# Chunked decay attention with a ternary, top-k sparse feed-forward layer

A Trainium2 kernel in raw Bass, and a series of changes to it. Each change is traced through the code, then its result is given.

The preamble turns two weight matrices into ternary form in `hl`, transposes them by DMA into `wsynT` and `woutT`, and splits the query, key and value weights into high and low parts. Then `run_steps` drives every engine through a software pipeline over 32 tiles of 128 rows, with a middle part in `Fori` and the ends unrolled; in one step the tiles `a`, `b`, `t`, `u` and `d` stand at five different stages. TensorE forms projections, scores, state products and the feed-forward sums in PSUM banks, while ScalarE, VectorE and GpSimd evacuate, normalise, select the largest entries and update `state`. SP loads `x` into a ring of five slots, transposes activations and stores `o`. In the steps, order between engines comes from named semaphores, most of whose awaited counts are computed from the tile number by `wait`.

## The inputs

The reference program's inputs, by name, type and shape:

~~~text
L0_attn_x: float32 [4, 1024, 512]
L0_attn_Wq: float32 [512, 512]
L0_attn_Wk: float32 [512, 512]
L0_attn_Wv: float32 [512, 512]
L0_attn_Wo: float32 [512, 512]
L0_attn_rms_w: float32 [512]
L0_ffn_W_syn: float32 [2048, 512]
L0_ffn_b_syn: float32 [2048]
L0_ffn_W_out: float32 [512, 2048]
L0_ffn_b_out: float32 [512]
L0_ffn_gamma: float32 [512]
L0_ffn_beta: float32 [512]
~~~

## The kernel

This version passes the check below. Parts that the changes do not touch are left out, as marked.

~~~python
from contextlib import ExitStack
import concourse.bass as bass
from concourse import mybir
F32 = mybir.dt.float32
F16 = mybir.dt.float16
BF16 = mybir.dt.bfloat16
I32 = mybir.dt.int32
ALU = mybir.AluOpType
ACT = mybir.ActivationFunctionType
AX = mybir.AxisListType
PMAX = bass.bass_isa.ReduceOp.max
PADD = bass.bass_isa.ReduceOp.add
P = 128
E = 512
H, DH = 16, 32
HG = H // 4
N = 2048
KB = E // P
NB = N // P
TOPK = max(1, int(N * (1.0 - 0.9)))
NT = 32
CHUNKS = 8
RING = 5
XS = 256.0
LN_EPS = 1e-5
RANKS = 32
AIM = 19.5
SEGS = 16
SEG = N // SEGS
BIG = 3.0e38
FB = 3 + 2 * (TOPK // 8)
assert TOPK % 8 != 0
def build(nc, x, Wq, Wk, Wv, Wo, rms_w, W_syn, b_syn, W_out, b_out, gamma, beta,
          t_rot, t_dmask, t_qdec, t_kdec, t_rc, t_bd, t_keep, t_ident, t_iota, out):
    ctx = ExitStack()
    with ctx:
        def sb(name, shape, dt):
            return ctx.enter_context(nc.sbuf_tensor(name, shape, dt))[:]
        def pb(name):
            return ctx.enter_context(nc.psum_tensor(name, [P, 512], F32))[:]
        def sem(name):
            return ctx.enter_context(nc.semaphore(name))
# ... lines 43 to 65 left out
        BQ = area2[:, 0:2048].rearrange("p (g j c) -> p g j c", g=HG, j=4)
# ... lines 67 to 72 left out
        mask = sb("mask", [P, N], BF16)
        hl = sb("hl", [P, 2, N], F16)
        xr = sb("xr", [P, RING, E], F32)
        xn = sb("xn", [P, RING, E], F32)
# ... lines 77 to 82 left out
        y = sb("y", [P, E], F32)
        kvm = y
        kvs = sq.rearrange("p g c -> p (g c)")
        o = sb("o", [P, E], F32)
# ... lines 87 to 93 left out
        def col(name, n=1):
            k = names.setdefault(name, sum(m for m in widths.values()))
            widths.setdefault(name, n)
            return c[:, k:k + n]
# ... lines 98 to 100 left out
        veR, rstdR = col("veR"), col("rstdR")
        mhalf, half = col("mhalf"), col("half")
        nt0, nt1, pre, t2 = col("nt0"), col("nt1"), col("pre"), col("t2")
        s1, s2, clt, rank, val, m8, fail, thr = (col(k) for k in ("s1", "s2", "clt", "rank", "val", "m8", "fail", "thr"))
        ndh, off, vq = col("ndh"), col("off"), col("vq")
        gs, so, down = col("gs"), col("so"), col("down", 3)
        fb8 = col("fb8", 8)
        failint = sb("failint", [P, 1], I32)
        pc = sb("pc", [P, 64], F32)
        rmsw = sb("rmsw", [P, KB], F32)
        proj = [pb("proj0"), pb("proj1")]
        sring = [pb("sring0"), pb("sring1")]
        p_inter, p_av, p_ffn, p_wo = pb("p_inter"), pb("p_av"), pb("p_ffn"), pb("p_wo")
        S = {k: sem(k) for k in (
            "w_loaded0", "w_loaded1", "w_loaded2", "w_loaded3", "b_loaded", "t_loaded", "wo_loaded",
            "prep_act", "prep_dve", "prep_pool", "tern_done", "ternT0", "ternT1", "w_ready",
            "x_loaded0", "x_loaded1", "ln_stat", "rstd_ready", "r256_ready", "xn_ready", "xh_ready", "xl_ready", "xT_ready",
            "proj_done", "qkv_out", "z_out", "rot_step", "vd_ready", "beta_added", "xnb_ready",
            "qkT_done", "q_blocked", "kT_ready", "scores_done", "P_ready", "inter_done", "av_done",
            "inter_out", "aT_ready", "sq_ready", "kv_done", "ss_done", "veR_ready", "rstdR_ready", "wo_done", "att_added",
            "kvm_ready", "kvs_ready", "state_ready",
            "guess_step", "guess_ready", "sum1", "sum2", "nt_step", "count_done", "w_out", "seg_done", "top_step",
            "fail_ready", "fail_all", "general", "thr_ready", "h_ready", "hi_ready", "lo_ready", "hiT", "loT",
            "ffn_done", "y_ready", "yst", "rstdD_ready", "yg_ready", "out_ready", "out_stored", "seed", "passed")}
        block = ctx.enter_context(nc.Block())
        class Tile:
            def __init__(self, i, k):
                self.n = i * 2 + k
                self.par = k % 2
                self.half = i + k // 2
                self.known = isinstance(i, int)
        def wait(eng, name, tile, per, n):
            value = tile.n * per + n
            if tile.known and value <= 0:
                return
            eng.wait_ge(S[name], value)
        def apart(eng):
            eng.sem_inc(S["passed"], 1)
        def slot(ring, t):
            return ring[:, bass.ds(t.n % RING, 1), :].rearrange("p a n -> p (a n)") if not t.known else ring[:, t.n % RING, :]
        def run_steps(eng, step):
            for s in range(-2, 2):
                step(eng, s // 2, s % 2)
            with eng.Fori(1, NT // 2 - 1) as i:
                step(eng, i, 0)
                step(eng, i, 1)
            for s in range(NT - 2, NT + 2):
                step(eng, s // 2, s % 2)
        def stage(i, p, k):
            t = Tile(i, p + k)
            return t if not t.known or 0 <= t.n < NT else None
        @block.sync
        def _(sp):
            ws = W_syn.rearrange("(b p) d -> p b d", p=P)
            a1 = area1.rearrange("p (b d) -> p b d", d=E)
            a2 = area2.rearrange("p (m b d) -> p m b d", m=3, b=KB)
            for q in range(4):
                sp.dma_start(a1[:, 4 * q:4 * q + 4, :], ws[:, 4 * q:4 * q + 4, :]).then_inc(S[f"w_loaded{q}"], 16)
            for m, W in enumerate((Wq, Wk, Wv)):
                sp.dma_start(a2[:, m], W.rearrange("(b p) n -> p b n", p=P)).then_inc(S["t_loaded"], 16)
            for q in range(4):
                sp.wait_ge(S["tern_done"], q + 1)
                for b in range(4):
                    sp.dma_start_transpose(wsynT[:, :, (4 * q + b) * P:(4 * q + b + 1) * P],
                                           hl[:, q % 2, b * E:(b + 1) * E]).then_inc(S[f"ternT{q % 2}"], 16)
            wt = W_out.rearrange("(b p) n -> p b n", p=P)
            a1o = area1.rearrange("p (b n) -> p b n", n=N)
            for q in range(4):
                sp.dma_start(a1o[:, q, :], wt[:, q, :]).then_inc(S[f"w_loaded{q}"], 16)
            for q in range(4):
                sp.wait_ge(S["tern_done"], 4 + q + 1)
                sp.dma_start_transpose(woutT[:, :, q * P:(q + 1) * P], hl[:, q % 2, :]).then_inc(S[f"ternT{q % 2}"], 16)
            def step(sp, i, p):
                a, u, d = stage(i, p, 2), stage(i, p, -1), stage(i, p, -2)
                if a:
                    wait(sp, "out_ready", a, 1, -RING + 1)
                    apart(sp)
                    sp.dma_start(slot(xr, a), x[bass.ds(a.n * P, P), :] if not a.known else x[a.n * P:(a.n + 1) * P, :]
                                 ).then_inc(S[f"x_loaded{a.par}"], 16)
                if u:
                    wait(sp, "hi_ready", u, 1, 1)
                    apart(sp)
                    wait(sp, "ffn_done", u, 1, 0)
                    apart(sp)
                    sp.dma_start_transpose(hT[:, 0:NB, :], hl[:, 0, :]).then_inc(S["hiT"], 16)
                if a:
                    wait(sp, "xh_ready", a, 1, 1)
                    apart(sp)
                    wait(sp, "xl_ready", a, 1, 1)
                    apart(sp)
                    wait(sp, "proj_done", a, 7, -7)
                    apart(sp)
                    sp.dma_start_transpose(xT[:, a.par], xhl.rearrange("p a n -> p (a n)")).then_inc(S["xT_ready"], 16)
                if u:
                    wait(sp, "lo_ready", u, 1, 1)
                    apart(sp)
                    sp.dma_start_transpose(hT[:, NB:2 * NB, :], hl[:, 1, :]).then_inc(S["loT"], 16)
                if d:
                    wait(sp, "out_ready", d, 1, 1)
                    apart(sp)
                    sp.dma_start(out[bass.ds(d.n * P, P), :] if not d.known else out[d.n * P:(d.n + 1) * P, :], o
                                 ).then_inc(S["out_stored"], 16)
            run_steps(sp, step)
            sp.wait_ge(S["out_stored"], 16 * NT)
        @block.scalar
        def _(act):
            def load(dst, src, name):
                act.dma_start(dst, src).then_inc(S[name], 16)
# ... lines 209 to 218 left out
            load(rc, t_rc, "wo_loaded")
            load(bd, t_bd, "wo_loaded")
            load(keep, t_keep, "wo_loaded")
            load(ident, t_ident, "wo_loaded")
            load(iota, t_iota, "wo_loaded")
            for w in range(2):
                for q in range(4):
                    act.wait_ge(S[f"w_loaded{q}"], 16 * (w + 1))
                    if w or q:
                        act.wait_ge(S["prep_act"], 4 * w + q)
                    if w and not q:
                        act.wait_ge(S["tern_done"], 4)
                    nc.scalar.activation(mask, area1[:, q * N:(q + 1) * N], ACT.Abs,
                                         accum_out=pc[:, 4 * w + q:4 * w + q + 1]).then_inc(S["prep_act"], 1)
            for m in range(3):
                act.wait_ge(S["prep_dve"], 2 + m)
                nc.scalar.activation(wqkv[:, 0, :, m * E:(m + 1) * E],
                                     area2.rearrange("p (m b d) -> p m b d", m=3, b=KB)[:, m],
                                     ACT.Copy).then_inc(S["prep_act"], 1)
            def step(act, i, p):
                a, b, t, u = stage(i, p, 2), stage(i, p, 1), stage(i, p, 0), stage(i, p, -1)
                if t:
                    wait(act, "guess_ready", t, 1, 1)
                    wait(act, "z_out", t, 4, 4)
                    wait(act, "w_out", t, 1, 0)
                    nc.scalar.activation(mask, z[:, t.par, :], ACT.Sign, bias=nt0, accum_out=s1).then_inc(S["sum1"], 1)
                    wait(act, "nt_step", t, 5, 2)
                    nc.scalar.activation(mask, z[:, t.par, :], ACT.Sign, bias=nt1, accum_out=s2).then_inc(S["sum2"], 1)
                if u:
                    wait(act, "h_ready", u, 1, 1)
                    wait(act, "hiT", u, 16, 0)
                    nc.scalar.activation(hl[:, 0, :], masked, ACT.Copy).then_inc(S["hi_ready"], 1)
                if a:
                    wait(act, "xn_ready", a, 1, 1)
                    wait(act, "xT_ready", a, 16, 0)
                    nc.scalar.activation(xhl[:, 0, :], slot(xn, a), ACT.Copy).then_inc(S["xh_ready"], 1)
                if t:
                    wait(act, "qkT_done", t, 2, 1)
                    wait(act, "scores_done", t, 4, 0)
                    for j in range(4):
                        r = slice(32 * j, 32 * j + 32)
                        nc.scalar.activation(BQ[r, :, j, :], sring[0][r].rearrange("p (g c) -> p g c", g=HG),
                                             ACT.Copy).then_inc(S["q_blocked"], 1)
                    wait(act, "qkT_done", t, 2, 2)
                    nc.scalar.activation(kT.rearrange("p g c -> p (g c)"), sring[1], ACT.Copy).then_inc(S["kT_ready"], 1)
                if b:
                    for m in range(3):
                        wait(act, "proj_done", b, 7, m + 1)
                        if m == 0:
                            wait(act, "kv_done", b, 1, -1)
                            wait(act, "vd_ready", b, 1, -1)
                        dst = qk[:, b.par, m * E:(m + 1) * E] if m < 2 else v[:, b.par, :]
                        nc.scalar.activation(dst, proj[(b.par + m) % 2], ACT.Copy,
                                             scale=down[:, m:m + 1]).then_inc(S["qkv_out"], 1)
                if t:
                    wait(act, "state_ready", t, 1, 0)
                    wait(act, "aT_ready", t, 1, 1)
                    wait(act, "ss_done", t, 1, 0)
                    nc.scalar.activation(sq, aT, ACT.Square).then_inc(S["sq_ready"], 1)
            run_steps(act, step)
        @block.gpsimd
        def _(pool):
            nc.gpsimd.memset(mhalf, -0.5).then_inc(S["prep_pool"], 1)
            nc.gpsimd.memset(half, 0.5).then_inc(S["prep_pool"], 1)
            nc.gpsimd.memset(ones, 1.0).then_inc(S["prep_pool"], 1)
            nc.gpsimd.memset(state, 0.0).then_inc(S["prep_pool"], 1)
            pool.wait_ge(S["prep_dve"], 1)
            nc.gpsimd.partition_all_reduce(pc[:, 17:18], pc[:, 16:17], P, PADD).then_inc(S["prep_pool"], 1)
            pool.wait_ge(S["w_ready"], 1)
            nc.gpsimd.partition_all_reduce(pc[:, 27:30], pc[:, 24:27], P, PMAX).then_inc(S["prep_pool"], 1)
            pool.wait_ge(S["w_ready"], 2)
            nc.gpsimd.partition_all_reduce(pc[:, 19:20], pc[:, 18:19], P, PADD).then_inc(S["prep_pool"], 1)
            pool.wait_ge(S["wo_loaded"], 11 * 16)
            pool.wait_ge(S["prep_dve"], 8)
            nc.gpsimd.memset(BQ, 0.0).then_inc(S["prep_pool"], 1)
            def step(pool, i, p):
                a, b, t, u, d = (stage(i, p, k) for k in (2, 1, 0, -1, -2))
                if t:
                    wait(pool, "qkv_out", t, 3, 3)
                    wait(pool, "kv_done", t, 1, 0)
                    nc.gpsimd.tensor_tensor(vd.rearrange("p (h e) -> p h e", h=H),
                                            v[:, t.par, :].rearrange("p (h e) -> p h e", h=H),
                                            kdec.unsqueeze(2).to_broadcast([P, H, DH]), ALU.mult).then_inc(S["vd_ready"], 1)
                if u:
                    wait(pool, "veR_ready", u, 1, 1)
                    nc.gpsimd.tensor_tensor(rstdR, veR, mhalf, ALU.pow).then_inc(S["rstdR_ready"], 1)
                    wait(pool, "kvs_ready", u, 1, 1)
                    nc.gpsimd.tensor_tensor(state, kvs, kvm, ALU.add).then_inc(S["state_ready"], 1)
                if a:
                    wait(pool, "ln_stat", a, 3, 3)
                    nc.gpsimd.tensor_tensor(rstd, ve, mhalf, ALU.pow).then_inc(S["rstd_ready"], 1)
                if u:
                    wait(pool, "hi_ready", u, 1, 1)
                    wait(pool, "loT", u, 16, 0)
                    nc.gpsimd.tensor_tensor(hl[:, 1, :], masked, hl[:, 0, :], ALU.subtract).then_inc(S["lo_ready"], 1)
                if d:
                    wait(pool, "yst", d, 3, 3)
                    nc.gpsimd.tensor_tensor(rstdD, veD, mhalf, ALU.pow).then_inc(S["rstdD_ready"], 1)
                if t:
                    wait(pool, "count_done", t, 1, 1)
                    if u:
                        wait(pool, "lo_ready", u, 1, 1)
                    nc.gpsimd.tensor_tensor(masked, z[:, t.par, :], mask, ALU.mult).then_inc(S["w_out"], 1)
                if a:
                    wait(pool, "xh_ready", a, 1, 1)
                    apart(pool)
                    nc.gpsimd.tensor_tensor(xhl[:, 1, :], slot(xn, a), xhl[:, 0, :], ALU.subtract).then_inc(S["xl_ready"], 1)
                    wait(pool, "xl_ready", a, 1, 1)
                    apart(pool)
                    nc.gpsimd.tensor_tensor(slot(xn, a), slot(xn, a), boutx, ALU.add).then_inc(S["xnb_ready"], 1)
                    apart(pool)
                    nc.gpsimd.tensor_tensor(slot(xr, a), slot(xr, a), bet, ALU.add).then_inc(S["beta_added"], 1)
                if b:
                    wait(pool, "qkv_out", b, 3, 2)
                    ch = b.n % CHUNKS
                    trig = (rot[:, bass.ds(ch, 1)].rearrange("p a f e -> p (a f) e") if not b.known else rot[:, ch])
                    q4 = qk[:, b.par, :].rearrange("p (h a e) -> p h a e", a=2, e=16)
                    r4 = rt.rearrange("p (h a e) -> p h a e", a=2, e=8)
                    cos = trig[:, 0, :].unsqueeze(1).unsqueeze(1).to_broadcast([P, 2 * H, 2, 8])
                    for a_ in range(2):
                        sn = trig[:, 1 + a_, :].unsqueeze(1).to_broadcast([P, 2 * H, 8])
                        apart(pool)
                        nc.gpsimd.tensor_tensor(r4[:, :, a_], q4[:, :, 1 - a_, 0:8], sn,
                                                ALU.mult).then_inc(S["rot_step"], 1)
                    wait(pool, "rot_step", b, 4, 2)
                    apart(pool)
                    nc.gpsimd.tensor_tensor(q4[:, :, :, 0:8], q4[:, :, :, 0:8], cos, ALU.mult).then_inc(S["rot_step"], 1)
                    wait(pool, "rot_step", b, 4, 3)
                    nc.gpsimd.tensor_tensor(q4[:, :, :, 0:8], q4[:, :, :, 0:8], r4, ALU.add).then_inc(S["rot_step"], 1)
                if t:
                    wait(pool, "fail_ready", t, 1, 1)
                    apart(pool)
                    nc.gpsimd.partition_all_reduce(failint, fail, P, PMAX).then_inc(S["fail_all"], 1)
            run_steps(pool, step)
        @block.tensor
        def _(pe):
            pe.wait_ge(S["prep_dve"], 8)
            pe.wait_ge(S["prep_pool"], 8)
            for q in range(2):
                pe.wait_ge(S[f"ternT{q}"], 160)
            def step(pe, i, p):
                b, t, u, d = (stage(i, p, k) for k in (1, 0, -1, -2))
                def projection(n):
                    wait(pe, "xT_ready", b, 16, 16)
                    if n < 2:
                        wait(pe, "z_out", b, 4, n - 1)
                    elif n < 5:
                        wait(pe, "qkv_out", b, 3, n - 1)
                    else:
                        wait(pe, "z_out", b, 4, n - 4)
                    if n < 3:
                        pairs = [(k + KB * l, wqkv[:, w, k, n * E:(n + 1) * E]) for k in range(KB)
                                 for l, w in ((0, 0), (0, 1), (1, 0))]
                    else:
                        pairs = [(k, wsynT[:, k % KB, (n - 3) * 512:(n - 2) * 512]) for k in range(2 * KB)]
                    bank = proj[(b.par + n) % 2]
                    for m, (k, w) in enumerate(pairs):
                        last = nc.tensor.matmul(bank, xT[:, b.par, k, :], w, start=m == 0, stop=m == len(pairs) - 1)
                    last.then_inc(S["proj_done"], 1)
                def scores(g):
                    wait(pe, "q_blocked", t, 4, 4)
                    wait(pe, "kT_ready", t, 1, 1)
                    if g >= 2:
                        wait(pe, "P_ready", t, 4, g - 1)
                    nc.tensor.matmul(sring[g % 2], kT[:, g, :], BQ[:, g].rearrange("p j c -> p (j c)"),
                                     start=True, stop=True).then_inc(S["scores_done"], 1)
                def values(g):
                    wait(pe, "P_ready", t, 4, g + 1)
                    if g == 0:
                        wait(pe, "aT_ready", t, 1, 0)
                    for j in range(4):
                        h = 4 * g + j
                        last = nc.tensor.matmul(p_av[32 * j:32 * j + 32, g * P:(g + 1) * P],
                                                v[:, t.par, h * DH:(h + 1) * DH], Pr[:, g % 2, j, :],
                                                start=True, stop=True)
                    last.then_inc(S["av_done"], 1)
                if d:
                    wait(pe, "hiT", d, 16, 16)
                    wait(pe, "y_ready", d, 1, 0)
                    for k in range(2 * NB):
                        if k == NB:
                            wait(pe, "loT", d, 16, 16)
                        last = nc.tensor.matmul(p_ffn, hT[:, k, :], woutT[:, k % NB, :], start=k == 0,
                                                stop=k == 2 * NB - 1)
                    last.then_inc(S["ffn_done"], 1)
                if t:
                    wait(pe, "rot_step", t, 4, 4)
                    if t.known:
                        pe.wait_ge(S["wo_loaded"], 11 * 16)
                    for m in range(2):
                        if m == 0:
                            wait(pe, "kvm_ready", t, 1, 0)
                        else:
                            wait(pe, "veR_ready", t, 1, 0)
                        for g in range(HG):
                            last = nc.tensor.transpose(sring[m][:, g * P:(g + 1) * P],
# ... lines 415 to 419 left out
                if t:
                    wait(pe, "q_blocked", t, 4, 4)
                    wait(pe, "state_ready", t, 1, 0)
                    wait(pe, "inter_out", t, 1, 0)
                    for g in range(HG):
                        for j in range(4):
# ... lines 426 to 445 left out
                if t:
                    wait(pe, "vd_ready", t, 1, 1)
                    wait(pe, "P_ready", t, 4, 3)
                    for g in range(HG):
                        last = nc.tensor.matmul(sring[0][:, g * P:(g + 1) * P],
                                                qk[:, t.par, E + g * P:E + (g + 1) * P],
                                                vd[:, g * P:(g + 1) * P], start=True, stop=True)
# ... lines 453 to 455 left out
                if t:
                    wait(pe, "sq_ready", t, 1, 1)
                    wait(pe, "P_ready", t, 4, 4)
                    for g in range(HG):
                        last = nc.tensor.matmul(sring[1][:, 0:1], sq[:, g, :], ones, start=g == 0, stop=g == HG - 1)
                    last.then_inc(S["ss_done"], 1)
                    wait(pe, "att_added", t, 1, 0)
                    for g in range(HG):
                        last = nc.tensor.matmul(p_wo, aT[:, g, :], wo[:, g, :], start=g == 0, stop=g == HG - 1)
                    last.then_inc(S["wo_done"], 1)
            run_steps(pe, step)
        @block.vector
        def _(dve):
            done = [0]
            def then(ins):
                done[0] += 1
                ins.then_inc(S["seed"], 1)
                dve.wait_ge(S["seed"], done[0])
            def pow2(dst, src):
                then(nc.vector.tensor_scalar(dst.bitcast(I32), src.bitcast(I32), 0x7F800000, None, ALU.bitwise_and))
            def ternary(w, q, lo, hi):
                src = area1[:, q * N:(q + 1) * N]
                n = 4 * w + q
                if n >= 2:
                    dve.wait_ge(S[f"ternT{q % 2}"], 64 * (n // 2) if n < 6 else 144)
                then(nc.vector.tensor_scalar(mask, src, lo, None, ALU.is_lt))
                nc.vector.scalar_tensor_tensor(hl[:, q % 2, :], src, hi, mask, ALU.is_gt,
                                               ALU.subtract).then_inc(S["tern_done"], 1)
                dve.wait_ge(S["tern_done"], n + 1)
            dve.wait_ge(S["prep_act"], 4)
            nc.vector.reduce_sum(pc[:, 16:17], pc[:, 0:4], AX.X).then_inc(S["prep_dve"], 1)
            dve.wait_ge(S["prep_pool"], 5)
            scale_syn = pc[:, 20:21]
            then(nc.vector.tensor_scalar(scale_syn, pc[:, 17:18], 1.0 / (N * E), None, ALU.mult))
            then(nc.vector.tensor_scalar(pc[:, 21:22], scale_syn, 1e-8, 0.5, ALU.add, ALU.mult))
            then(nc.vector.tensor_scalar(pc[:, 22:23], pc[:, 21:22], -1.0, None, ALU.mult))
            for q in range(4):
                ternary(0, q, pc[:, 22:23], pc[:, 21:22])
            a2 = area2.rearrange("p (m n) -> p m n", m=3)
            dve.wait_ge(S["t_loaded"], 48)
            then(nc.vector.tensor_reduce(pc[:, 24:27], a2, AX.X, ALU.max))
            then(nc.vector.tensor_reduce(pc[:, 30:33], a2, AX.X, ALU.min))
            then(nc.vector.tensor_scalar(pc[:, 30:33], pc[:, 30:33], -1.0, None, ALU.mult))
            nc.vector.tensor_tensor(pc[:, 24:27], pc[:, 24:27], pc[:, 30:33], ALU.max).then_inc(S["w_ready"], 1)
            dve.wait_ge(S["prep_pool"], 6)
            then(nc.vector.tensor_scalar(pc[:, 27:30], pc[:, 27:30], 1e-30, None, ALU.max))
            pow2(pc[:, 33:36], pc[:, 27:30])
# ... lines 503 to 505 left out
            for m in range(3):
                nc.vector.tensor_scalar(a2[:, m], a2[:, m], pc[:, 36 + m:37 + m], None, ALU.mult).then_inc(S["prep_dve"], 1)
            for m in range(3):
                dve.wait_ge(S["prep_act"], 8 + m + 1)
                dve.wait_ge(S["prep_dve"], 2 + m)
                w4 = area2.rearrange("p (m b d) -> p m b d", m=3, b=KB)[:, m]
                nc.vector.tensor_tensor(wqkv[:, 1, :, m * E:(m + 1) * E], w4, wqkv[:, 0, :, m * E:(m + 1) * E],
                                        ALU.subtract).then_inc(S["prep_dve"], 1)
            dve.wait_ge(S["b_loaded"], 64)
            then(nc.vector.tensor_reduce(pc[:, 40:41], gb, AX.X, ALU.max))
# ... lines 516 to 527 left out
            for k in range(KB):
                then(nc.vector.tensor_scalar(wo[:, k, :], wo[:, k, :], rmsw[:, k:k + 1], None, ALU.mult))
            dve.wait_ge(S["prep_act"], 8)
            nc.vector.reduce_sum(pc[:, 18:19], pc[:, 4:8], AX.X).then_inc(S["w_ready"], 1)
            dve.wait_ge(S["prep_pool"], 7)
            then(nc.vector.tensor_scalar(pc[:, 45:46], pc[:, 19:20], 1.0 / (N * E), None, ALU.mult))
            then(nc.vector.tensor_scalar(pc[:, 46:47], pc[:, 45:46], 1e-8, 0.5, ALU.add, ALU.mult))
            then(nc.vector.tensor_scalar(pc[:, 47:48], pc[:, 46:47], -1.0, None, ALU.mult))
            then(nc.vector.scalar_tensor_tensor(so, pc[:, 45:46], XS / 16384.0, pc[:, 43:44], ALU.mult, ALU.mult))
            for q in range(4):
                ternary(1, q, pc[:, 47:48], pc[:, 46:47])
            nc.vector.tensor_scalar(pc[:, 48:49], pc[:, 47:48], 0.0, None, ALU.mult).then_inc(S["prep_dve"], 1)
            def step(dve, i, p):
                a, b, t, u, d = (stage(i, p, k) for k in (2, 1, 0, -1, -2))
                def probs(g):
                    wait(dve, "scores_done", t, 4, g + 1)
                    wait(dve, "av_done", t, 4, g - 1)
                    nc.vector.tensor_tensor(Pr[:, g % 2], sring[g % 2].rearrange("p (j c) -> p j c", j=4),
                                            dmask[:, 4 * g:4 * g + 4, :], ALU.mult).then_inc(S["P_ready"], 1)
                def z_chunk(n):
                    wait(dve, "proj_done", b, 7, 4 + n)
                    if n == 0:
                        wait(dve, "h_ready", b, 1, -1)
                    nc.vector.scalar_tensor_tensor(z[:, b.par, n * 512:(n + 1) * 512], proj[(b.par + 3 + n) % 2], gs,
                                                   gb[:, n * 512:(n + 1) * 512], ALU.mult, ALU.add).then_inc(S["z_out"], 1)
                def segments(k):
                    wait(dve, "w_out", t, 1, 1)
                    wait(dve, "top_step", t, 12, 0)
                    for n in range(4 * k, 4 * k + 4):
                        apart(dve)
                        nc.vector.max(cand[:, 0, 8 * n:8 * n + 8], masked[:, n * SEG:(n + 1) * SEG]).then_inc(S["seg_done"], 1)
                if u:
                    wait(dve, "kv_done", u, 1, 1)
                    wait(dve, "state_ready", u, 1, 0)
                    wait(dve, "out_ready", u, 1, -1)
                    ch = u.n % CHUNKS
                    kp = keep[:, bass.ds(ch, 1)] if not u.known else keep[:, ch:ch + 1]
                    nc.vector.scalar_tensor_tensor(kvm, sring[0], kp, bd, ALU.mult, ALU.mult).then_inc(S["kvm_ready"], 1)
                    wait(dve, "ss_done", u, 1, 1)
                    nc.vector.scalar_tensor_tensor(kvs, state, kp, rc, ALU.mult, ALU.mult).then_inc(S["kvs_ready"], 1)
                    nc.vector.tensor_scalar(veR, sring[1][:, 0:1], 1.0 / E, LN_EPS, ALU.mult, ALU.add).then_inc(S["veR_ready"], 1)
                    wait(dve, "fail_all", u, 1, 1)
                    apart(dve)
                    missed = dve.value_load(failint[0:1, 0:1])
                    with dve.If(missed > 0):
                        wait(dve, "seg_done", u, 16, 16)
                        nc.vector.tensor_copy(masked, z[:, u.par, :]).then_inc(S["general"], 1)
                        with dve.Fori(0, TOPK // 8) as r:
                            dve.wait_ge(S["general"], u.n * FB + r * 2 + 1)
                            apart(dve)
                            nc.vector.max(fb8, masked).then_inc(S["general"], 1)
                            dve.wait_ge(S["general"], u.n * FB + r * 2 + 2)
                            apart(dve)
                            nc.vector.match_replace(masked, fb8, masked, -BIG).then_inc(S["general"], 1)
                        dve.wait_ge(S["general"], u.n * FB + FB - 2)
                        apart(dve)
                        nc.vector.max(fb8, masked).then_inc(S["general"], 1)
                        dve.wait_ge(S["general"], u.n * FB + FB - 1)
                        nc.vector.tensor_copy(val, fb8[:, TOPK % 8 - 1:TOPK % 8]).then_inc(S["general"], 1)
                    with dve.Else():
                        dve.sem_inc(S["general"], FB)
                    dve.wait_ge(S["general"], u.n * FB + FB)
                    nc.vector.tensor_scalar(thr, val, 0.0, None, ALU.max).then_inc(S["thr_ready"], 1)
# ... lines 591 to 596 left out
                if a:
                    dve.wait_ge(S[f"x_loaded{a.par}"], a.half * 16 + 16)
                    nc.vector.bn_stats(st6[:, 0, :], slot(xr, a)).then_inc(S["ln_stat"], 1)
                    wait(dve, "ln_stat", a, 3, 1)
                    apart(dve)
                    nc.vector.bn_aggr(mv, st6[:, 0:1, :]).then_inc(S["ln_stat"], 1)
                    wait(dve, "ln_stat", a, 3, 2)
# ... lines 604 to 640 left out
                                            ALU.mult).then_inc(S["xn_ready"], 1)
                if t:
                    wait(dve, "nt_step", t, 5, 2)
                    nc.vector.tensor_scalar(pre, nt1, off, None, ALU.subtract).then_inc(S["nt_step"], 1)
                    wait(dve, "sum2", t, 1, 1)
                    wait(dve, "nt_step", t, 5, 3)
                    nc.vector.tensor_scalar(pre, s2, ndh, pre, ALU.mult, ALU.add).then_inc(S["nt_step"], 1)
                    wait(dve, "nt_step", t, 5, 4)
                    nc.vector.tensor_scalar(t2, pre, -1.0, None, ALU.mult).then_inc(S["nt_step"], 1)
                    wait(dve, "nt_step", t, 5, 5)
                    nc.vector.tensor_scalar(mask, z[:, t.par, :], t2, 0.0, ALU.is_lt, ALU.add,
                                            accum_out=clt).then_inc(S["count_done"], 1)
                if d:
                    wait(dve, "ffn_done", d, 1, 1)
                    wait(dve, "xnb_ready", d, 1, 1)
                    wait(dve, "out_ready", d, 1, 0)
                    wait(dve, "state_ready", d, 1, 2 if u else 1)
                    nc.vector.scalar_tensor_tensor(y, p_ffn, so, slot(xn, d), ALU.mult, ALU.add).then_inc(S["y_ready"], 1)
                    wait(dve, "y_ready", d, 1, 1)
                    nc.vector.bn_stats(st6[:, 1, :], y).then_inc(S["yst"], 1)
                    wait(dve, "yst", d, 3, 1)
                    apart(dve)
                    nc.vector.bn_aggr(mvD, st6[:, 1:2, :]).then_inc(S["yst"], 1)
                    wait(dve, "yst", d, 3, 2)
                    nc.vector.tensor_scalar(veD, mvD[:, 1:2], 1.0 / (XS * XS), LN_EPS, ALU.mult, ALU.add).then_inc(S["yst"], 1)
                    nc.vector.scalar_tensor_tensor(y, y, mvD[:, 0:1], gam, ALU.subtract, ALU.mult).then_inc(S["yg_ready"], 1)
                    wait(dve, "rstdD_ready", d, 1, 1)
                    nc.vector.tensor_scalar(rD, rstdD, 1.0 / XS, None, ALU.mult).then_inc(S["yg_ready"], 1)
                    wait(dve, "yg_ready", d, 2, 2)
                    wait(dve, "out_stored", d, 16, 0)
                    wait(dve, "att_added", d, 1, 1)
                    nc.vector.scalar_tensor_tensor(o, y, rD, slot(xr, d), ALU.mult, ALU.add).then_inc(S["out_ready"], 1)
                if t:
                    probs(0)
# ... lines 675 to 700 left out
                if t:
# ... lines 702 to 706 left out
                    for r in range(RANKS // 8):
                        apart(dve)
                        nc.vector.max(top[:, 8 * r:8 * r + 8], cand[:, r % 2, :]).then_inc(S["top_step"], 1)
                        if r < RANKS // 8 - 1:
# ... lines 711 to 724 left out
_INS = ["L0_attn_x", "L0_attn_Wq", "L0_attn_Wk", "L0_attn_Wv", "L0_attn_Wo", "L0_attn_rms_w", "L0_ffn_W_syn",
        "L0_ffn_b_syn", "L0_ffn_W_out", "L0_ffn_b_out", "L0_ffn_gamma", "L0_ffn_beta"]
def tables():
# ... lines 728 to 743 left out
    bd = np.tile(blocks, (1, HG))
    rc = np.concatenate([blocks * np.repeat(rg[g] ** 128.0, DH)[:, None] for g in range(HG)], 1)
    keep = np.tile((np.arange(CHUNKS) < CHUNKS - 1).astype(f), (P, 1))
    iota = np.tile(np.arange(1, RANKS + 1, dtype=f), (P, 1))
# ... lines 748 to 750 left out
def kernel(**inputs):
# ... lines 752 to 757 left out
    for name in _INS:
# ... lines 759 to 764 left out
        args.append(nc.dram_tensor(f"in_{name}_dram", a.shape, _mybir.dt.from_np(a.dtype), kind="ExternalInput").ap())
    for name, a in tables().items():
        arrays[f"{name}_dram"] = a
        args.append(nc.dram_tensor(f"{name}_dram", a.shape, _mybir.dt.from_np(a.dtype), kind="ExternalInput").ap())
    args.append(nc.dram_tensor("out_0_dram", (NT * P, E), F32, kind="ExternalOutput").ap())
# ... lines 770 to 773 left out
~~~

## The check

Each version is built for the chip and then run in the instruction-level simulator with its race detector on. The run must end, and the outputs must be finite and agree with the reference within bounds. A version can fail by a data race (a PSUM bank conflict among them), a semaphore race, a deadlock, NaN or inf, wrong values, a read of memory that it has not written, or a refusal by the build. The simulator fills memory that was never written with NaN and refuses most reads of bytes that still belong to an earlier tile.

## Change 1, to the kernel above

~~~diff
--- before.py
+++ after.py
@@ -121,7 +121,7 @@
             "kvm_ready", "kvs_ready", "state_ready",
             "guess_step", "guess_ready", "sum1", "sum2", "nt_step", "count_done", "w_out", "seg_done", "top_step",
             "fail_ready", "fail_all", "general", "thr_ready", "h_ready", "hi_ready", "lo_ready", "hiT", "loT",
-            "ffn_done", "y_ready", "yst", "rstdD_ready", "yg_ready", "out_ready", "out_stored", "seed", "passed")}
+            "ffn_done", "y_ready", "yst", "rstdD_ready", "yg_ready", "out_ready", "out_stored", "seed")}
         block = ctx.enter_context(nc.Block())
         class Tile:
             def __init__(self, i, k):
@@ -135,7 +135,7 @@
                 return
             eng.wait_ge(S[name], value)
         def apart(eng):
-            eng.sem_inc(S["passed"], 1)
+            eng.wait_ge(S["w_ready"], 1)
         def slot(ring, t):
             return ring[:, bass.ds(t.n % RING, 1), :].rearrange("p a n -> p (a n)") if not t.known else ring[:, t.n % RING, :]
         def run_steps(eng, step):
~~~

The change removes the semaphore `passed` and makes `apart` wait for `w_ready` to reach 1 where it incremented `passed`. Two things are to be checked: whether `w_ready` reaches 1 without depending on any engine held in `apart`, and whether a wait separates the instructions around each `apart` call, inside `Fori` too, as the build and run need.

DVE adds to `w_ready` twice ahead of its steps: on the `tensor_tensor` into `pc[:, 24:27]` and on the `reduce_sum` into `pc[:, 18:19]`. Up to the first it waits, besides its own `seed` and `tern_done`, on `prep_act` 4, `prep_pool` 5, `ternT0` and `ternT1` 64 and `t_loaded` 48, all raised by code that stands before `run_steps`. Pool enters its steps after `pool.wait_ge(S["w_ready"], 2)`. SP enters after `tern_done` 8, and `ternary(1, 0, ...)` gives the fifth only after `prep_pool` 7, which Pool adds behind that same wait. The count is thus 2 before SP, Pool or DVE comes to an `apart` in a step, and it never falls.

`eng.wait_ge(S["w_ready"], 1)` carries a constant, so it takes no loop register. It sits between, for example, `wait(dve, "ln_stat", a, 3, 1)` and `bn_aggr`, where the increment sat. Constant waits already stand before `dma_start_transpose` and `partition_all_reduce` in the preamble, and register-valued waits already follow one another in `Fori`, as `guess_ready`, `z_out` and `w_out` on ACT. Every named wait that orders data remains, and `passed` leaves the tuple together with its use in `apart`.

Verdict: it passes the check.

Result: the version passed the check.

## Change 2, to the kernel above

~~~diff
--- before.py
+++ after.py
@@ -653,8 +653,7 @@
                 if d:
                     wait(dve, "ffn_done", d, 1, 1)
                     wait(dve, "xnb_ready", d, 1, 1)
-                    wait(dve, "out_ready", d, 1, 0)
-                    wait(dve, "state_ready", d, 1, 2 if u else 1)
+                    wait(dve, "state_ready", d, 1, 2)
                     nc.vector.scalar_tensor_tensor(y, p_ffn, so, slot(xn, d), ALU.mult, ALU.add).then_inc(S["y_ready"], 1)
                     wait(dve, "y_ready", d, 1, 1)
                     nc.vector.bn_stats(st6[:, 1, :], y).then_inc(S["yst"], 1)
~~~

The change deletes the vector engine's `out_ready` wait ahead of the write of `y` and makes the `state_ready` wait there ask for `d.n + 2` in every step. Two things are to be checked: whether the previous tile's read of `y` into `o` is ordered before this write, and whether `state_ready` reaches the count asked for in every step, including those without `u`.

The line that reads `y` into `o` adds 1 to `out_ready`. Ahead of `kvm`, which is the same buffer (`kvm = y`), `wait(dve, "out_ready", u, 1, -1)` still asks for `u.n - 1`, and `u.n - 1` equals `d.n`. Wherever `u` exists, the previous tile's read is therefore ordered. `run_steps` ends at s = NT + 1 = 33, where `d.n` is 31 and `u` would be 32, so `stage` returns `None`. There this wait is absent, and no printed wait in its place covers the read of `y` for the tile before. Whether that gap matters does not come up, because the write stands behind the `state_ready` wait.

Pool adds to `state_ready` only under `if u`, once for each of tiles 0 to 31, so 32 times. With `u` present, `d.n + 2` equals `u.n + 1` and is met. At s = 33 the wait asks for 31 + 2 = 33, and Pool has no `u` to supply it. DVE halts before `y`, so `yst` stays at 3 * 31 = 93 while Pool's `d` part waits for 96. SP waits for `out_ready` 32 with 31 given. None of the three can move.

Verdict: it deadlocks.

Result: the version deadlocked.

~~~text
DeadlockException: Deadlock detected!
simulate(): machine quiescent with 8 timeline(s) still parked — deadlock:
  The program has branches, so an instruction said to be still to come may never run.
  Core 0: DVE is stuck at I-3893 (TensorScalarPtr, kernel.py:657): state_ready (Sem148) is 32 and must be >= 33. Everything found on this core that adds to it has run; PL I-953 (TensorTensor, kernel.py:306) is the last in program order.
  Core 0: SP is stuck at I-277 (EventSemaphore, just before kernel.py:201): out_ready (Sem172) is 31 and must be >= 32. DVE I-3907 (TensorScalarPtr, kernel.py:671) would add 1, but comes 8 instructions after I-3893, where DVE is stuck.
[cut]
~~~

## Change 3, to the kernel above

~~~diff
--- before.py
+++ after.py
@@ -113,7 +113,7 @@
         p_inter, p_av, p_ffn, p_wo = pb("p_inter"), pb("p_av"), pb("p_ffn"), pb("p_wo")
         S = {k: sem(k) for k in (
             "w_loaded0", "w_loaded1", "w_loaded2", "w_loaded3", "b_loaded", "t_loaded", "wo_loaded",
-            "prep_act", "prep_dve", "prep_pool", "tern_done", "ternT0", "ternT1", "w_ready",
+            "prep_act", "prep_dve", "prep_pool", "tern_done", "ternT", "w_ready",
             "x_loaded0", "x_loaded1", "ln_stat", "rstd_ready", "r256_ready", "xn_ready", "xh_ready", "xl_ready", "xT_ready",
             "proj_done", "qkv_out", "z_out", "rot_step", "vd_ready", "beta_added", "xnb_ready",
             "qkT_done", "q_blocked", "kT_ready", "scores_done", "P_ready", "inter_done", "av_done",
@@ -162,14 +162,14 @@
                 sp.wait_ge(S["tern_done"], q + 1)
                 for b in range(4):
                     sp.dma_start_transpose(wsynT[:, :, (4 * q + b) * P:(4 * q + b + 1) * P],
-                                           hl[:, q % 2, b * E:(b + 1) * E]).then_inc(S[f"ternT{q % 2}"], 16)
+                                           hl[:, q % 2, b * E:(b + 1) * E]).then_inc(S["ternT"], 16)
             wt = W_out.rearrange("(b p) n -> p b n", p=P)
             a1o = area1.rearrange("p (b n) -> p b n", n=N)
             for q in range(4):
                 sp.dma_start(a1o[:, q, :], wt[:, q, :]).then_inc(S[f"w_loaded{q}"], 16)
             for q in range(4):
                 sp.wait_ge(S["tern_done"], 4 + q + 1)
-                sp.dma_start_transpose(woutT[:, :, q * P:(q + 1) * P], hl[:, q % 2, :]).then_inc(S[f"ternT{q % 2}"], 16)
+                sp.dma_start_transpose(woutT[:, :, q * P:(q + 1) * P], hl[:, q % 2, :]).then_inc(S["ternT"], 16)
             def step(sp, i, p):
                 a, u, d = stage(i, p, 2), stage(i, p, -1), stage(i, p, -2)
                 if a:
@@ -179,15 +179,12 @@
                                  ).then_inc(S[f"x_loaded{a.par}"], 16)
                 if u:
                     wait(sp, "hi_ready", u, 1, 1)
-                    apart(sp)
                     wait(sp, "ffn_done", u, 1, 0)
                     apart(sp)
                     sp.dma_start_transpose(hT[:, 0:NB, :], hl[:, 0, :]).then_inc(S["hiT"], 16)
                 if a:
                     wait(sp, "xh_ready", a, 1, 1)
-                    apart(sp)
                     wait(sp, "xl_ready", a, 1, 1)
-                    apart(sp)
                     wait(sp, "proj_done", a, 7, -7)
                     apart(sp)
                     sp.dma_start_transpose(xT[:, a.par], xhl.rearrange("p a n -> p (a n)")).then_inc(S["xT_ready"], 16)
@@ -354,8 +351,7 @@
         def _(pe):
             pe.wait_ge(S["prep_dve"], 8)
             pe.wait_ge(S["prep_pool"], 8)
-            for q in range(2):
-                pe.wait_ge(S[f"ternT{q}"], 160)
+            pe.wait_ge(S["ternT"], 16 * 20)
             def step(pe, i, p):
                 b, t, u, d = (stage(i, p, k) for k in (1, 0, -1, -2))
                 def projection(n):
@@ -477,7 +473,7 @@
                 src = area1[:, q * N:(q + 1) * N]
                 n = 4 * w + q
                 if n >= 2:
-                    dve.wait_ge(S[f"ternT{q % 2}"], 64 * (n // 2) if n < 6 else 144)
+                    dve.wait_ge(S["ternT"], 64 * (n - 1) if n <= 5 else 256 + 16 * (n - 5))
                 then(nc.vector.tensor_scalar(mask, src, lo, None, ALU.is_lt))
                 nc.vector.scalar_tensor_tensor(hl[:, q % 2, :], src, hi, mask, ALU.is_gt,
                                                ALU.subtract).then_inc(S["tern_done"], 1)
@@ -560,10 +556,10 @@
                     wait(dve, "kv_done", u, 1, 1)
                     wait(dve, "state_ready", u, 1, 0)
                     wait(dve, "out_ready", u, 1, -1)
+                    nc.vector.tensor_tensor(kvm, sring[0], bd, ALU.mult).then_inc(S["kvm_ready"], 1)
+                    wait(dve, "ss_done", u, 1, 1)
                     ch = u.n % CHUNKS
                     kp = keep[:, bass.ds(ch, 1)] if not u.known else keep[:, ch:ch + 1]
-                    nc.vector.scalar_tensor_tensor(kvm, sring[0], kp, bd, ALU.mult, ALU.mult).then_inc(S["kvm_ready"], 1)
-                    wait(dve, "ss_done", u, 1, 1)
                     nc.vector.scalar_tensor_tensor(kvs, state, kp, rc, ALU.mult, ALU.mult).then_inc(S["kvs_ready"], 1)
                     nc.vector.tensor_scalar(veR, sring[1][:, 0:1], 1.0 / E, LN_EPS, ALU.mult, ALU.add).then_inc(S["veR_ready"], 1)
                     wait(dve, "fail_all", u, 1, 1)
@@ -653,8 +649,7 @@
                 if d:
                     wait(dve, "ffn_done", d, 1, 1)
                     wait(dve, "xnb_ready", d, 1, 1)
-                    wait(dve, "out_ready", d, 1, 0)
-                    wait(dve, "state_ready", d, 1, 2 if u else 1)
+                    wait(dve, "state_ready", d, 1, 2)
                     nc.vector.scalar_tensor_tensor(y, p_ffn, so, slot(xn, d), ALU.mult, ALU.add).then_inc(S["y_ready"], 1)
                     wait(dve, "y_ready", d, 1, 1)
                     nc.vector.bn_stats(st6[:, 1, :], y).then_inc(S["yst"], 1)
~~~

The change merges `ternT0` and `ternT1` into `ternT`, drops three `apart(sp)` calls, the `kp` factor in `kvm` and an `out_ready` wait, and always waits for `state_ready` at `d.n + 2`. Two things are to be checked: whether each `ternT` count proves that the transposes reading the `hl` half about to be overwritten have landed, and whether `state_ready` reaches every count awaited.

For each `q`, SP waits for `tern_done` at `q + 1` and issues four transposes from `hl[:, q % 2, ...]`, each worth 16 on `ternT`. No line between `q` = 0 and `q` = 1 waits for one to land. DVE runs n = 0 and n = 1 without a `ternT` wait, so eight transposes worth 128 can be in flight when n = 2 asks for 64 * (2 - 1) = 64. The Trainium skill, "DMA: Bandwidth & Descriptors", states that completion is not FIFO per issuing engine and that two DMAs in flight on one semaphore can fill each other's count. Increments from half 1 can thus make up the 64 while a transpose still reads `hl[:, 0, ...]`, which `scalar_tensor_tensor` then overwrites: a semaphore race.

Pool adds to `state_ready` once per `u`, 32 times in all, yet the last step, with `d.n` = 31, asks for 33. Without `kp`, `kvm` also leaves `state` nonzero after chunk 7, where `keep` is 0. Both faults lie in the steps, behind the preamble, so the race on `ternT` is met first.

Verdict: it fails with a semaphore race.

Result: the version failed with a semaphore race.

~~~text
SemaphoreRace: DVE (I-2237) waits for semaphore $111 ternT >= 64, which can be met by SP (I-60) (incremented it to 16), SP (I-61) (incremented it to 32), SP (I-62) (incremented it to 48), SP (I-63) (incremented it to 64) and also by SP (I-65) (incremented it to 80), SP (I-66) (incremented it to 96), SP (I-67) (incremented it to 112), SP (I-68) (incremented it to 128): on hardware the wait may pass after either.
~~~

## Change 4, to the kernel above

~~~diff
--- before.py
+++ after.py
@@ -135,7 +135,7 @@
                 return
             eng.wait_ge(S[name], value)
         def apart(eng):
-            eng.sem_inc(S["passed"], 1)
+            eng.wait_ge(S["w_ready"], 1)
         def slot(ring, t):
             return ring[:, bass.ds(t.n % RING, 1), :].rearrange("p a n -> p (a n)") if not t.known else ring[:, t.n % RING, :]
         def run_steps(eng, step):
~~~

The change makes `apart` wait for `w_ready` to reach 1 where it incremented `passed`, and leaves `passed` allocated. Two things are to be checked: whether a wait in that position separates the neighbouring waits and instructions, inside `Fori` too, as the build and run need, and whether `w_ready` is at 1 or on its way there, independently of the waiting engine, at every `apart` call.

`apart` stands, for example, between `wait(dve, "yst", d, 3, 1)` and `bn_aggr`, between `wait(sp, "proj_done", a, 7, -7)` and a transpose, and before each `nc.vector.max` in `segments`. The new body, `eng.wait_ge(S["w_ready"], 1)`, puts a wait with a constant count at those same points, so a register-valued wait is still not the direct neighbour of these instructions. Rows of waits are already built inside `Fori`: DVE has `kv_done`, `state_ready` and `out_ready` before `kvm`. The waits that order data are untouched; the body of `apart` named no tile or buffer. An allocated `passed` without increments costs only its semaphore.

`w_ready` gets its two increments from DVE ahead of DVE's steps. DVE then waits for `prep_pool` 7, and Pool adds the seventh only behind `pool.wait_ge(S["w_ready"], 2)`. Pool has thus seen 2 before its steps, and so has DVE through that wait. SP needs `tern_done` 8 first, whose last four increments come from `ternary(1, q, ...)`, later in DVE's program. At every printed `apart` call the count is already 2, so the wait is met on arrival and holds no engine.

Verdict: it passes the check.

Result: the version passed the check.
